# A change to a kernel

A Trainium2 kernel in raw Bass. Each change is traced through the code before it is run; then its result is given, and at the end why.

## The inputs

From the reference program:

~~~python
kernel_name = 'mk_gnn_ffn_d1_gnn_r32_d83b63'
~~~

The reference program's inputs, by name, type and shape:

~~~text
x: float32 [3125, 256]
src: int32 [53125]
dst: int32 [53125]
L0_gnn_W1: float32 [256, 256]
L0_gnn_b1: float32 [256]
L0_gnn_W2: float32 [256, 256]
L0_gnn_b2: float32 [256]
L0_gnn_W_ih: float32 [768, 256]
L0_gnn_b_ih: float32 [768]
L0_gnn_W_hh: float32 [768, 256]
L0_gnn_b_hh: float32 [768]
L0_ffn_Wg: float32 [256, 8]
L0_ffn_bg: float32 [8]
L0_ffn_bias: float32 [8]
L0_ffn_W1: float32 [8, 256, 512]
L0_ffn_b1: float32 [8, 512]
L0_ffn_W2: float32 [8, 512, 256]
L0_ffn_b2: float32 [8, 256]
~~~

## The kernel

This version passes the check below. Parts that the changes do not touch are left out, as marked.

~~~python
from contextlib import ExitStack
import concourse.bass as bass
from concourse import mybir
F32 = mybir.dt.float32
F32R = mybir.dt.float32r
F16 = mybir.dt.float16
F8 = mybir.dt.float8e4
I32 = mybir.dt.int32
U16 = mybir.dt.uint16
U32 = mybir.dt.uint32
ALU = mybir.AluOpType
ACT = mybir.ActivationFunctionType
AX = mybir.AxisListType
P = 128
N = 3125
D = 256
E = 53125
STEPS = 6
DT = D // P
NT = (N + P - 1) // P
NPAD = NT * P
TAIL = N - (NT - 1) * P
# ... lines 23 to 27 left out
WIN_COL = [t * P for t in WIN_T0]
WIN_LEN = [n * P for n in WIN_TILES]
WIN_LEN[-1] = N + N % 2 - WIN_COL[-1]
SW = 16
# ... lines 32 to 43 left out
USES = (NT + 1) // 2
USE_WIN = [max(w for w in range(NW) if WIN_T0[w] <= min(2 * u + 1, NT - 1)) for u in range(USES)]
EARLY = max(u for u in range(USES) if USE_WIN[u] < NW - 1) + 1
FILL_A = sum(USE_WIN[u] < 3 for u in range(USES))
FILL_B = sum(USE_WIN[u] < 5 for u in range(USES))
GATE_OPS = 9
# ... lines 50 to 61 stand in the diff
def gnn_ffn(nc, x, src, dst, W1, b1, W2, b2, W_ih, b_ih, W_hh, b_hh, Wg, bg, bias, F1, fb1, F2, fb2, out):
    stack = ExitStack()
    with stack:
        sems = {}
        def sem(name):
            if name not in sems:
                sems[name] = stack.enter_context(nc.semaphore(name))
            return sems[name]
        def allocator(scope):
            return lambda name, shape, dt: scope.enter_context(nc.sbuf_tensor(name, shape, dt))
# ... lines 72 to 77 stand in the diff
        gnn = ExitStack()
        gb = allocator(gnn)
        w1t = [gb(f"w1t_{p}", [P, DT, D], F32R) for p in ("hi", "lo")]
        wct = [gb(f"wct_{p}", [P, DT, G3], F32R) for p in ("hi", "lo")]
        wht = [gb(f"wht_{p}", [P, DT, G3], F32R) for p in ("hi", "lo")]
        b1_rows = gb("b1_rows", [P, D], F32R)
# ... lines 84 to 112 left out
        bb = allocator(bs)
# ... lines 114 to 121 left out
        turn_row = bb("turn_row", [P, TURN_SLOTS], F32)
        iota_key = bb("iota_key", [P, NT * SW], F16)
        iota_row = bb("iota_row", [P, P], F16)
        slice_off = bb("slice_off", [P, NSL], F32)
        hot_key = [bb(f"hot_key{s}", [P, NT * SW], F16) for s in range(2 * SLOTS)]
        hot_row = [bb(f"hot_row{s}", [P, P], F16) for s in range(2 * SLOTS)]
# ... lines 128 to 133 stand in the diff
        bnd = bb("bnd", [P, 2, 2], F32)
        small = bb("small", [P, 16], F32)
        smalli = bb("smalli", [P, 16], I32)
        b1_col = bb("b1_col", [P, DT], F32)
        b2_col = bb("b2_col", [P, DT], F32)
        bih_col = bb("bih_col", [P, GT], F32)
# ... lines 140 to 157 left out
        gate_z = ss("gate_z", [P, 512], F32)
        x_new = ss("x_new", [P, DT, 512], F32)
        steps.close()
        adj_scope.close()
# ... lines 162 to 175 stand in the diff
        expo2 = nb("expo2", [P, NT], F32)
        norm2.close()
        gate = ExitStack()
        tb = allocator(gate)
# ... lines 180 to 208 stand in the diff
        block = stack.enter_context(nc.Block())
        exact_sum = picked[:, 0, 0:NT * SW]
        exact_part = [trash[i] for i in range(2)]
        EXACT_STORED = 32 * NSL + 1
# ... lines 213 to 219 left out
        def _(sp):
# ... lines 221 to 223 left out
            for buf, inp in ((e_src, src), (e_dst, dst)):
                sp.dma_start(buf[:, 0:full // P, :], inp[0:full * P].rearrange("(g p e) -> p g e", p=P, e=P)).then_inc(sem("edges"), 16)
                sp.dma_start(buf[0:rest, full // P, :], inp[full * P:(full + rest) * P].rearrange("(p e) -> p e", e=P)).then_inc(sem("edges"), 16)
# ... lines 227 to 231 left out
            sp.dma_start(win[:], W_ih.rearrange("(t p) i -> p t i", p=P)).then_inc(inputs, 16)
            sp.dma_start(whn[:], W_hh.rearrange("(t p) i -> p t i", p=P)).then_inc(inputs, 16)
            for buf, inp in ((b1_col, b1), (b2_col, b2), (bih_col, b_ih), (bhh_col, b_hh)):
                sp.dma_start(buf[:], inp.rearrange("(t p) -> p t", p=P), allow_slow_non_contiguous=True).then_inc(inputs, 16)
# ... lines 236 to 241 stand in the diff
            sp.dma_start(bound_row[:], bound_dram.rearrange("(a p) b -> a (p b)", a=1)).then_inc(sem("bound_in"), 16)
            slow = if_slow(sp)
            with sp.If(slow > 0):
                with sp.Fori(0, NSL) as sl:
                    c0 = sp.snap(sl * SW)
# ... lines 247 to 251 left out
                def load_planes(w):
                    n, c0 = WIN_LEN[w], WIN_COL[w]
                    for i in range(2):
                        sp.dma_start(planes[:, i, :, 0:n], plane_dram[i][:, :, c0:c0 + n]).then_inc(sem("planes_in"), 16)
# ... lines 256 to 262 left out
                        load_planes((w + 1) % NW)
                for w in range(NW - 1):
                    sp.wait_ge(sem("msg_sums"), half(STEPS - 1, w, 2))
                    load_planes(w + 1)
# ... lines 267 to 327 stand in the diff
            pool.affine_select(out=ident[:], in_=ident[:], compare_op=ALU.not_equal, fill=1.0, base=0,
                               pattern=[[-1, P]], channel_multiplier=1).then_inc(sem("ident_ready"), 1)
            pool.iota(chunk_id[:], [[1, CG * P]], base=0, channel_multiplier=0, allow_small_or_imprecise_dtypes=True).then_inc(sem("iotas"), 1)
            pool.iota(slice_id[:], [[P, 2]], base=0, channel_multiplier=1, allow_small_or_imprecise_dtypes=True).then_inc(sem("iotas"), 1)
            pool.iota(iota_key[:], [[1, NT * SW]], base=0, channel_multiplier=0, allow_small_or_imprecise_dtypes=True).then_inc(sem("iotas"), 1)
            pool.iota(iota_row[:], [[1, P]], base=0, channel_multiplier=0, allow_small_or_imprecise_dtypes=True).then_inc(sem("iotas"), 1)
            pool.iota(slice_off[:], [[KEY, NSL]], base=0, channel_multiplier=0, allow_small_or_imprecise_dtypes=True).then_inc(sem("iotas"), 1)
            pool.iota(slot_id[:], [[1, SLOTS]], base=0, channel_multiplier=0, allow_small_or_imprecise_dtypes=True).then_inc(sem("iotas"), 1)
            pool.iota(part_id[:], [[P, CG]], base=0, channel_multiplier=1, allow_small_or_imprecise_dtypes=True).then_inc(sem("iotas"), 1)
            pool.memset(minus_exact[:], -float(EXACT8)).then_inc(sem("stage_free"), 2)
            pool.memset(expo[:], -0.5).then_inc(sem("p0"), 1)
            pool.wait_ge(sem("p0"), 2)
            pool.wait_ge(sem("var_ready"), 1)
            pool.tensor_tensor(rstd[:], rstd[:], expo[:], ALU.pow).then_inc(sem("rstd_ready"), 1)
            with pool.Fori(0, TURNS) as i:
                for b in range(GROUP):
                    if b % 2:
                        pool.wait_ge(sem("stage_full"), GROUP * i + (b + 5))
                        pool.tensor_copy(adj[:].bitcast(U32)[:, :, bass.ds(i * (GROUP * SW // 4) + (b - 1) * SW // 4, 2 * SW // 4)],
                                         stage[b // 2][:].bitcast(U32)).then_inc(sem("stage_free"), 1)
            slow = if_slow(pool)
            with pool.If(slow > 0):
                with pool.Fori(0, NSL) as sl:
                    pool.wait_ge(sem("exact_hi"), sl + 2)
                    pool.tensor_tensor(exact_part[1][:], exact_sum, exact_part[0][:], ALU.subtract).then_inc(sem("exact_split"), 1)
            pool.wait_ge(sem("state_lo"), NW * (STEPS + 1))
            pool.memset(x1[:, NT - 1, :], 0.0).then_inc(sem("x1_clear"), 1)
            pool.memset(expo2[:], -0.5).then_inc(sem("p0"), 1)
# ... lines 356 to 363 stand in the diff
                return [w[:, k, e, :] for w in f1w]
            return [w[:, 2 * (k - DT):2 * (k - DT) + 2, e, :] for w in f2w]
        @block.vector
        def _(dve):
            chain = [0]
            def link(ins):
                chain[0] += 1
                ins.then_inc(sem("dve_prep"), 1)
                dve.wait_ge(sem("dve_prep"), chain[0])
# ... lines 373 to 382 left out
            v.tensor_reduce(lim[:, 0, :], e_f[2][:], AX.X, ALU.min).then_inc(sem("lims"), 1)
            v.tensor_reduce(lim[:, 1, :], e_f[2][:], AX.X, ALU.max).then_inc(sem("lims"), 1)
# ... lines 385 to 396 left out
            dve.wait_ge(sem("iotas"), 7)
# ... lines 398 to 426 left out
            v.tensor_scalar(rstd[:], mv[:, :, 1], 1e-5, None, ALU.add).then_inc(sem("var_ready"), 1)
# ... lines 428 to 457 left out
            v.tensor_tensor(w1t[1][:], bank[4][:].rearrange("p (t j) -> p t j", t=DT), w1t[0][:].bitcast(F32), ALU.subtract).then_inc(sem("w_lo"), 1)
# ... lines 459 to 461 left out
            v.tensor_tensor(b1_rows[32:33, :], bank[5][32:33, 0:D], b1_rows[32:33, :].bitcast(F32), ALU.subtract).then_inc(sem("b1_done"), 1)
# ... lines 463 to 466 left out
            for j in range(4):
                t, c = j // 2, j % 2
                dve.wait_ge(sem("w_hi"), 2 + j)
                v.tensor_tensor(wht[1][:, t, c * 384:(c + 1) * 384], bank[j % 2][:, 0:384],
                                wht[0][:, t, c * 384:(c + 1) * 384].bitcast(F32), ALU.subtract).then_inc(sem("w_lo"), 1)
# ... lines 472 to 491 left out
            for u in range(USES):
                m = min(2, NT - 2 * u) * P
                dve.wait_ge(sem("xt_hi"), u + 1)
# ... lines 495 to 497 left out
                ins.then_inc(*((sem("xt_lo"), 1) if u < USES - 1 else (sem("state_lo"), NW)))
            dve.wait_ge(sem("slot_tables"), 1)
            with dve.Fori(0, TURNS) as i:
                dve.wait_ge(sem("hots_full"), GROUP * i + GROUP)
                v.tensor_copy(turn_row[:], slot_row[:].rearrange("p a b -> p (a b)")[:, bass.ds(i * TURN_SLOTS, TURN_SLOTS)])
                v.tensor_copy(turn_key[:], slot_key[:].rearrange("p a b -> p (a b)")[:, bass.ds(i * TURN_SLOTS, TURN_SLOTS)]).then_inc(sem("turn_key"), 1)
# ... lines 504 to 522 left out
            with dve.If(slow > 0):
# ... lines 524 to 526 left out
                with dve.Fori(0, NSL) as sl:
                    first = dve.value_load(bound_row[0:1, bass.ds(2 * sl, 1)], min_val=0, max_val=NCH)
                    end = dve.value_load(bound_row[0:1, bass.ds(2 * sl + 1, 1)], min_val=0, max_val=NCH)
                    with dve.Fori(first, end) as c:
                        dve.wait_ge(sem("chunk_used"), dve.snap(taken) + 1)
                        v.tensor_scalar(hot_row[0][:], iota_row[:], row_t[:, bass.ds(c, 1)], None, ALU.is_equal)
                        v.tensor_scalar(hot_key[0][:], iota_key[:], slice_off[:, bass.ds(sl, 1)], key_t[:, bass.ds(c, 1)],
                                        ALU.add, ALU.is_equal).then_inc(sem("chunk_hot"), 1)
# ... lines 535 to 555 left out
            def gates(s, w, f):
                n, c0 = WIN_LEN[w], WIN_COL[w]
# ... lines 558 to 587 left out
            def state_lo(s, w):
                n, c0 = WIN_LEN[w], WIN_COL[w]
# ... lines 590 to 594 left out
            with dve.Fori(0, STEPS) as s:
# ... lines 596 to 603 left out
                for u in range(FILL_A):
                    relu_lo(USES * s + USES + u, u)
                gates(s, NW - 1, 0)
                for u in range(FILL_A, FILL_B):
                    relu_lo(USES * s + USES + u, u)
                gates(s, NW - 1, 1)
# ... lines 610 to 616 stand in the diff
                m = min(2, NT - 2 * u)
                dve.wait_ge(sem("rows"), u + 1)
                xs = x1[:, 2 * u:2 * u + m, :].rearrange("p t d -> p (t d)")
                v.tensor_tensor(xs, xs, bank[u % 2][:, 0:m * D], ALU.add).then_inc(sem("x1_sum"), 1)
            dve.wait_ge(sem("x1_sum"), USES)
# ... lines 622 to 627 left out
            v.tensor_scalar(rstd2[:], mv2[:, :, 1], 1e-5, None, ALU.add).then_inc(sem("var_ready"), 1)
            dve.wait_ge(sem("rstd_ready"), 2)
            dve.wait_ge(sem("x1_out"), 16)
            for t in range(NT):
                v.tensor_scalar(x1[:, t, :], x1[:, t, :], mv2[:, t, 0:1], rstd2[:, t:t + 1], ALU.subtract, ALU.mult)\
                 .then_inc(sem("x1_norm"), 1)
            for u in range(USES):
                m = min(2, NT - 2 * u) * P
                dve.wait_ge(sem("x2t_hi"), u + 1)
                v.tensor_tensor(x_lo[:, :, 2 * P * u:2 * P * u + m],
                                bank[2 + u % 2][:, 0:DT * m].rearrange("p (t n) -> p t n", t=DT),
                                x_hi[:, :, 2 * P * u:2 * P * u + m].bitcast(F32), ALU.subtract).then_inc(sem("x2t_lo"), 1)
            dve.wait_ge(sem("gate_in"), 64)
            dve.wait_ge(sem("x2t_lo"), USES)
# ... lines 642 to 650 stand in the diff
            def over_experts(k):
                return top[:, k, :].rearrange("p (t a) -> p t a", a=1).broadcast_to([P, NT, NX])
            link(v.tensor_tensor(logit[:], lg, bg_b[:, 0:1, :].broadcast_to([P, NT, NX]), ALU.add))
            link(v.tensor_tensor(logit[:], logit[:], bg_b[:, 1:2, :].broadcast_to([P, NT, NX]), ALU.add))
            for k, hot_k in enumerate((hot1, hot2)):
                link(v.tensor_reduce(top[:, k, :], logit[:], AX.X, ALU.max))
                link(v.tensor_tensor(cand[:], logit[:], over_experts(k), ALU.is_equal))
                link(v.tensor_scalar(cand[:], cand[:], float(-NX), float(NX), ALU.mult, ALU.add))
                link(v.tensor_tensor(cand[:], cand[:], eid[:], ALU.add))
                link(v.tensor_reduce(top[:, 4, :], cand[:], AX.X, ALU.min))
                link(v.tensor_tensor(hot_k[:], eid[:], over_experts(4), ALU.is_equal))
                if k == 0:
# ... lines 663 to 704 stand in the diff
            act.wait_ge(sem("w_tr"), 1)
            a.activation(w1t[0][:], bank[4][:].rearrange("p (t j) -> p t j", t=DT), ACT.Copy).then_inc(sem("w_hi"), 1)
            for j in range(4):
                t, c = j // 2, j % 2
                act.wait_ge(sem("w_tr"), 7 + j)
                a.activation(wht[0][:, t, c * 384:(c + 1) * 384], bank[j % 2][:, 0:384], ACT.Copy).then_inc(sem("w_hi"), 1)
            for j in range(4):
                t, c = j // 2, j % 2
                act.wait_ge(sem("wc_scaled"), 1 + j)
                a.activation(wct[0][:, t, c * 384:(c + 1) * 384], e_f[2][:].rearrange("p g e -> p (g e)")[:, 0:384], ACT.Copy).then_inc(sem("w_hi"), 1)
            for u in range(USES):
                m = min(2, NT - 2 * u) * P
                act.wait_ge(sem("xt"), u + 1)
                a.activation(x_hi[:, :, 2 * P * u:2 * P * u + m], bank[6 + u % 2][:, 0:DT * m].rearrange("p (t n) -> p t n", t=DT),
                             ACT.Copy).then_inc(sem("xt_hi"), 1)
            with act.Fori(0, TURNS) as i:
                for b in range(GROUP):
# ... lines 722 to 726 left out
                    a.activation(stage[b // 2][:, :, (b % 2) * SW:(b % 2 + 1) * SW], bank[b][:, 0:NT * SW].rearrange("p (q c) -> p q c", c=SW),
                                 ACT.Copy, saturate=False).then_inc(sem("stage_full"), 1)
            slow = if_slow(act)
            with act.If(slow > 0):
                with act.Fori(0, NSL) as sl:
# ... lines 732 to 734 left out
                    a.activation(exact_part[0][:], bank[0][:, 0:NT * SW], ACT.Copy).then_inc(sem("exact_hi"), 1)
# ... lines 736 to 743 left out
            def msg_hi(s, w):
# ... lines 745 to 747 left out
                for f in range(DT):
                    act.wait_ge(sem("msg_sums"), half(s, w, f) + 1)
                    a.activation(m_hi[:, f, 0:n], bank[2 * (w % 2) + f][:, 0:n], ACT.Copy).then_inc(sem("msg_hi"), 1)
            def gates(s, w, f):
# ... lines 752 to 755 left out
                a.activation(gate_a[:, 0:n], gate_a[:, 0:n], ACT.Sigmoid, bias=gate_bias[:, f:f + 1]).then_inc(sem("gate_acts"), 1)
                act.wait_ge(sem("gate_ops"), theirs + 2)
                a.activation(gate_z[:, 0:n], gate_z[:, 0:n], ACT.Sigmoid, bias=gate_bias[:, 2 + f:3 + f]).then_inc(sem("gate_acts"), 1)
                act.wait_ge(sem("gate_ops"), theirs + 5)
                a.activation(gate_a[:, 0:n], gate_a[:, 0:n], ACT.Tanh, bias=gate_bias[:, 4 + f:5 + f]).then_inc(sem("gate_acts"), 1)
            def state_hi(s, w):
                n, c0 = WIN_LEN[w], WIN_COL[w]
                act.wait_ge(sem("gate_ops"), half(s, w, 2) * GATE_OPS + LEAD)
                a.activation(x_hi[:, :, c0:c0 + n], x_new[:, :, 0:n], ACT.Copy).then_inc(sem("state_hi"), 1)
# ... lines 765 to 782 left out
            for u in range(USES):
                m = min(2, NT - 2 * u) * P
                act.wait_ge(sem("x2t"), u + 1)
                a.activation(x_hi[:, :, 2 * P * u:2 * P * u + m], bank[2 + u % 2][:, 0:DT * m].rearrange("p (t n) -> p t n", t=DT),
                             ACT.Copy).then_inc(sem("x2t_hi"), 1)
            act.wait_ge(sem("top_diff"), 1)
            a.activation(top[:, 2, :], top[:, 2, :], ACT.Exp).then_inc(sem("top_exp"), 1)
            for c in range(CHUNKS):
                act.wait_ge(sem(f"chunk_in{c % 4}"), 16 * (c // 4 + 1))
                hi, lo = chunk_dst(c)
# ... lines 793 to 817 stand in the diff
            pe.wait_ge(sem("ident_ready"), 1)
            pe.wait_ge(sem("keys"), 1)
            for g in range(CG):
                for i in range(2):
                    last = nc.tensor.transpose(bank[i][:, g * P:(g + 1) * P], e_f[i][:, g, :], ident[:])
# ... lines 823 to 882 left out
            for u in range(USES):
                m = min(2, NT - 2 * u)
                pe.wait_ge(sem("x_norm"), 2 * u + m)
                if u >= 2:
                    pe.wait_ge(sem("xt_lo"), u - 1)
# ... lines 888 to 894 left out
            for name, n in (("stage_full", 4), ("hot_free", 2), ("hots_full", GROUP)):
                mm(bank[5][:, 0:2], ones_h[:], ones_h[:, 0:2], start=True, stop=True).then_inc(sem(name), n)
            with pe.Fori(0, TURNS) as i:
                for b in range(GROUP):
# ... lines 899 to 904 left out
                    mm(bank[5][:, 0:2], ones_h[:], ones_h[:, 0:2], start=True, stop=True).then_inc(sem("hot_free"), 1)
# ... lines 906 to 915 left out
            mm(bank[3][0:1, 0:1], more[:, SL_T + 1:SL_T + 2], ones_f[:, 0:1], start=True, stop=True).then_inc(sem("slow_sum"), 1)
            pe.wait_ge(sem("deg_done"), NW)
            slow = if_slow(pe)
            with pe.If(slow > 0):
                for name in ("exact_stored", "exact_hi", "chunk_used"):
                    mm(bank[5][:, 0:2], ones_h[:], ones_h[:, 0:2], start=True, stop=True).then_inc(sem(name), 1)
# ... lines 922 to 924 left out
                with pe.Fori(0, NSL) as sl:
# ... lines 926 to 929 left out
                    with pe.Fori(first, end) as c:
                        pe.wait_ge(sem("chunk_hot"), pe.snap(taken) + 1)
# ... lines 932 to 934 left out
                    mm(bank[5][:, 0:2], ones_h[:], ones_h[:, 0:2], start=True, stop=True).then_inc(sem("exact_full"), 1)
# ... lines 936 to 945 left out
            def relu_sum(t, u):
                m = min(2, NT - 2 * u)
                if not isinstance(t, int) or u >= 2:
                    pe.wait_ge(sem("relu_lo"), USES * t + max(u - 1, 0))
# ... lines 950 to 960 left out
            def messages(s, w, f, q0, q1, exact):
                n, c0 = WIN_LEN[w], WIN_COL[w]
# ... lines 963 to 972 left out
            def gates(s, w, f):
                n, c0 = WIN_LEN[w], WIN_COL[w]
# ... lines 975 to 994 left out
            def all_steps(exact):
                with pe.Fori(0, STEPS) as s:
                    for u in range(FILL_B, EARLY):
                        relu_sum(s, u)
                    pe.wait_ge(sem("relu_lo"), USES * s + EARLY)
# ... lines 1000 to 1004 left out
                    pe.wait_ge(sem("relu_lo"), USES * s + USES)
# ... lines 1006 to 1024 left out
            pe.wait_ge(sem("ident_r"), 1)
            pe.wait_ge(sem("relu_lo"), USES * STEPS + FILL_B)
# ... lines 1027 to 1037 left out
            for u in range(USES):
                m = min(2, NT - 2 * u)
                pe.wait_ge(sem("x1_norm"), 2 * u + m)
                if u >= 2:
                    pe.wait_ge(sem("x2t_lo"), u - 1)
                for t in range(DT):
                    for k in range(m):
                        last = nc.tensor.transpose(bank[2 + u % 2][:, (t * m + k) * P:(t * m + k + 1) * P],
                                                   x1[:, 2 * u + k, t * P:(t + 1) * P], ident[:])
                last.then_inc(sem("x2t"), 1)
# ... lines 1048 to 1111 stand in the diff
    import numpy as _np
    import concourse.bacc as _bacc
    from concourse.bass_utils import run_bass_kernel_spmd as _run
    nc = _bacc.Bacc("TRN2", target_bir_lowering=False, num_devices=1)
# ... lines 1116 to 1124 left out
~~~

## The check

Each version is built for the chip and then run in the instruction-level simulator with its race detector on. The run must end, and the outputs must be finite and agree with the reference within bounds. A version can fail by a data race, a semaphore race, a deadlock, NaN or inf, wrong values, a read of memory that it has not written, or a refusal by the build. The simulator fills memory that was never written with NaN and refuses most reads of bytes that still belong to an earlier tile. The race detector takes semaphore waits and drains, with what follows from them, as order. Queue order serves between TensorE's matmuls and transposes, except in the row-tile case below; on another engine it does not order a compute instruction's write after an earlier compute instruction's read, whatever the distance. It also counts as data races, when nothing orders them, two engines on one PSUM bank and 32-partition quadrant, reads included; two matmuls from different row tiles of one tiling mode into one bank and quadrant; and two Pool instructions in which different Q7 cores both read or both write the same 16 partitions, the cores being counted from each operand's start partition. A wait on an engine's compute instruction covers its earlier compute instructions. Most reads of SBUF or PSUM bytes last written under another tensor's name are refused, padding included.

## Change 1, to the kernel above

~~~diff
--- before.py
+++ after.py
@@ -50,12 +50,11 @@
 NX = 8
 HID = 512
 HT = HID // P
-FW = 448
-FN = (N + FW - 1) // FW
-PIECES = 4
-FP = FW // PIECES
-FLAST = N - (FN - 1) * FW - (PIECES - 1) * FP
-COMB_BANK = (0, 1, 2, 3, 6, 7, 5)
+TILE = 512
+TT = TILE // P
+MAX_TILES = (2 * N + NX * (TILE - 1)) // TILE
+SLOT_ROWS = (MAX_TILES + 1) * TILE
+OUT_TILES = 5
 BLOCKS = NX * HT
 CHUNKS = 2 * DT * NX
 LEAD = 6
@@ -72,6 +71,26 @@
         sb = allocator(stack)
         bank = [stack.enter_context(nc.psum_tensor(f"bank{i}", [P, 512], F32)) for i in range(8)]
         ident = sb("ident", [P, P], F32)
+        tile_scope = ExitStack()
+        ab = allocator(tile_scope)
+        raw_scope = ExitStack()
+        raw = [allocator(raw_scope)(f"raw{i}", [P, HID], F32) for i in range(4)]
+        raw_scope.close()
+        h_hi = ab("h_hi", [P, HT, TILE], F32R)
+        h_lo = ab("h_lo", [P, HT, TILE], F32R)
+        act_h = [ab(f"act_h{i}", [P, TILE], F32) for i in range(2)]
+        slot_x = ab("slot_x", [P, TT, D], F32)
+        slot_y = ab("slot_y", [P, TT, D], F32)
+        xt_hi = ab("xt_hi", [P, DT, TILE], F32R)
+        xt_lo = ab("xt_lo", [P, DT, TILE], F32R)
+        out_bias = ab("out_bias", [P, NX, D], F32)
+        eid = ab("eid", [P, NT, NX], F32)
+        logit = ab("logit", [P, NT, NX], F32)
+        cand = ab("cand", [P, NT, NX], F32)
+        hot1 = ab("hot1", [P, NT, NX], F32)
+        hot2 = ab("hot2", [P, NT, NX], F32)
+        chosen = ab("chosen", [P, NT, NX], F16)
+        tile_scope.close()
         x_hi = sb("x_hi", [P, DT, NPAD], F32R)
         x_lo = sb("x_lo", [P, DT, NPAD], F32R)
         slow_flag = sb("slow_flag", [1, 1], I32)
@@ -128,6 +147,7 @@
         stage = [bb(f"stage{i}", [P, NT, 2 * SW], F8) for i in range(2)]
         trash = [bb(f"trash{i}", [P, NT * SW], F16) for i in range(GROUP)]
         over = bb("over", [P, NSL], F32)
+        zero_rows = bb("zero_rows", [P, D], F32)
         bound_row = bb("bound_row", [1, 2 * 2 * P], I32)
         bound = bb("bound", [P, 2, 2], I32)
         slice_id = bb("slice_id", [P, 2], F32)
@@ -162,14 +182,19 @@
         gnn.close()
         ffn = ExitStack()
         fb = allocator(ffn)
+        final = ExitStack()
+        y_pair = allocator(final)("y_pair", [P, NT, 2, D], F32)
+        final.close()
         f1w = [fb(f"f1w_{p}", [P, DT, NX, HID], F32R) for p in ("hi", "lo")]
         f2w = [fb(f"f2w_{p}", [P, HT, NX, D], F32R) for p in ("hi", "lo")]
-        ident_r = fb("ident_r", [P, P], F32R)
+        x1 = fb("x1", [P, NT, D], F32)
         hid_bias = fb("hid_bias", [P, BLOCKS], F32)
-        out_bias = fb("out_bias", [NX, D], F32)
+        top = fb("top", [P, 6, NT], F32)
+        slot_of = fb("slot_of", [P, 2, NT], U32)
+        tiles_of = fb("tiles_of", [P, NX + 1], I32)
         norm2 = ExitStack()
         nb = allocator(norm2)
-        x1 = nb("x1", [P, NT, D], F32)
+        ident_r = nb("ident_r", [P, P], F32R)
         st2 = nb("st2", [P, NT, 6], F32)
         mv2 = nb("mv2", [P, NT, 2], F32)
         rstd2 = nb("rstd2", [P, NT], F32)
@@ -180,29 +205,17 @@
         wg = tb("wg", [P, DT, NX], F32)
         wg_r = [tb(f"wg_{p}", [P, DT, NX], F32R) for p in ("hi", "lo")]
         bg_b = tb("bg_b", [P, 2, NX], F32)
-        eid = tb("eid", [P, NT, NX], F32)
-        logit = tb("logit", [P, NT, NX], F32)
-        cand = tb("cand", [P, NT, NX], F32)
-        hot1 = tb("hot1", [P, NT, NX], F32)
-        hot2 = tb("hot2", [P, NT, NX], F32)
-        top = tb("top", [P, 6, NT], F32)
-        comb_t = tb("comb_t", [NX, NPAD], F32)
         hid_bias_rows = tb("hid_bias_rows", [BLOCKS, P], F32)
-        raw = [tb(f"raw{i}", [P, HID], F32) for i in range(4)]
+        all_ones = tb("all_ones", [P, P], F16)
+        before = tb("before", [P, P], F16)
+        valid = tb("valid", [P, 2], F32)
+        room = tb("room", [P, 2, NX], F32)
+        roomi = tb("roomi", [P, NX], I32)
         gate.close()
-        hb_ = ExitStack()
-        hb = allocator(hb_)
-        act_h = [hb(f"act_h{i}", [P, FW], F32) for i in range(2)]
-        h_hi = [hb(f"h_hi{i}", [P, FW], F32R) for i in range(2)]
-        h_lo = [hb(f"h_lo{i}", [P, FW], F32R) for i in range(2)]
-        comb_b = [hb(f"comb_b{i}", [P, FW], F32) for i in range(4)]
-        comb_w = hb("comb_w", [NX, FW], F32)
-        y_t = hb("y_t", [P, DT, FW], F32)
-        y_rows = hb("y_rows", [FP, PIECES, D], F32)
-        hb_.close()
         ffn.close()
         x1_dram = nc.dram_tensor("x1_scratch", (NPAD, D), F32, kind="Internal").ap()
-        comb_dram = nc.dram_tensor("comb_scratch", (NX, NPAD), F32, kind="Internal").ap()
+        slot_in = nc.dram_tensor("slot_in", (SLOT_ROWS, D), F32, kind="Internal").ap()
+        slot_out = nc.dram_tensor("slot_out", (SLOT_ROWS, D), F32, kind="Internal").ap()
         plane_dram = [nc.dram_tensor(f"plane_scratch{i}", (P, NT, ACOLS), F16, kind="Internal").ap() for i in range(2)]
         bound_dram = nc.dram_tensor("bound_scratch", (2 * P, 2), I32, kind="Internal").ap()
         inputs = sem("inputs")
@@ -236,6 +249,10 @@
             sp.wait_ge(sem("xa_clear"), 1)
             sp.dma_start(xa[:, 0:NT - 1, :], x[0:(NT - 1) * P, :].rearrange("(t p) d -> p t d", p=P)).then_inc(sem("x_in"), 16)
             sp.dma_start(xa[0:TAIL, NT - 1, :], x[(NT - 1) * P:N, :]).then_inc(sem("x_in"), 16)
+            sp.wait_ge(sem("zero_rows"), 1)
+            for buf in (slot_in, slot_out):
+                sp.dma_start(buf.rearrange("(t p) d -> p t d", p=P),
+                             zero_rows[:].rearrange("p (a d) -> p a d", a=1).broadcast_to([P, SLOT_ROWS // P, D])).then_inc(sem("slots_zero"), 16)
             sp.wait_ge(sem("bound_col"), 1)
             sp.dma_start(bound_dram.rearrange("(t p) b -> p t b", p=P), bound[:]).then_inc(sem("bound_out"), 16)
             sp.wait_ge(sem("bound_out"), 16)
@@ -267,61 +284,55 @@
             sp.wait_ge(sem("x1_clear"), 1)
             sp.dma_start(x1[:, 0:NT - 1, :], x[0:(NT - 1) * P, :].rearrange("(t p) d -> p t d", p=P)).then_inc(sem("x_again"), 16)
             sp.dma_start(x1[0:TAIL, NT - 1, :], x[(NT - 1) * P:N, :]).then_inc(sem("x_again"), 16)
-            sp.dma_start(out_bias[:], fb2[:]).then_inc(sem("out_bias_in"), 16)
             sp.wait_ge(sem("x1_sum"), USES)
             sp.dma_start(x1_dram.rearrange("(t p) d -> p t d", p=P), x1[:]).then_inc(sem("x1_out"), 16)
-            sp.wait_ge(sem("x2t"), USES)
+            sp.wait_ge(sem("x1_norm"), NT)
             sp.dma_start(wg[:], Wg.rearrange("(t p) e -> p t e", p=P)).then_inc(sem("gate_in"), 16)
             sp.dma_start(bg_b[:, 0, :], bg.rearrange("(a e) -> a e", a=1).broadcast_to([P, NX])).then_inc(sem("gate_in"), 16)
             sp.dma_start(bg_b[:, 1, :], bias.rearrange("(a e) -> a e", a=1).broadcast_to([P, NX])).then_inc(sem("gate_in"), 16)
             sp.dma_start(hid_bias_rows[:], fb1.rearrange("e (t p) -> (e t) p", p=P)).then_inc(sem("gate_in"), 16)
+            sp.wait_ge(sem("logits"), 1)
+            for e in range(NX):
+                sp.dma_start(out_bias[:, e, :], fb2[e:e + 1, :].broadcast_to([P, D])).then_inc(sem("out_bias_in"), 16)
             for c in range(CHUNKS):
                 e, k = c // 4, c % 4
                 if c >= 4:
                     sp.wait_ge(sem("chunk_lo"), c - 3)
-                if c == CHUNKS // 2:
-                    sp.wait_ge(sem("comb_sb"), 1)
-                    sp.dma_start(comb_dram[:], comb_t[:]).then_inc(sem("comb_out"), 16)
                 if k < DT:
                     sp.dma_start(raw[c % 4][:], F1[e, k * P:(k + 1) * P, :]).then_inc(sem(f"chunk_in{c % 4}"), 16)
                 else:
                     h0 = (k - DT) * 2 * P
                     sp.dma_start(raw[c % 4][:].rearrange("p (t d) -> p t d", t=2),
                                  F2[e, h0:h0 + 2 * P, :].rearrange("(t p) d -> p t d", p=P)).then_inc(sem(f"chunk_in{c % 4}"), 16)
-            sp.wait_ge(sem("chunk_lo"), CHUNKS)
-            sp.wait_ge(sem("comb_out"), 16)
-            def load_comb(e, c0):
-                sp.dma_start(comb_b[e % 4][:], comb_dram[e:e + 1, bass.ds(c0, FW)].broadcast_to([P, FW]))\
-                  .then_inc(sem(f"comb_in{e % 4}"), 16)
-            for e in range(4):
-                load_comb(e, 0)
-            def load_rows(w):
-                sp.dma_start(comb_w[:], comb_dram[:, bass.ds(w * FW, FW)]).then_inc(sem("comb_w_in"), 16)
-                sp.dma_start(y_rows[:], x1_dram[bass.ds(w * FW, FW), :].rearrange("(j p) d -> p j d", p=FP)).then_inc(sem("x1_in"), 16)
-            def feed(w, experts):
-                for e in experts:
-                    sp.wait_ge(sem("h_scaled"), BLOCKS * w + HT * (e + 1))
-                    n = e + 4
-                    load_comb(n % NX, (w + n // NX) * FW)
-                sp.wait_ge(sem("y_ready"), (PIECES // 2) * (w + 1))
-            load_rows(0)
-            with sp.Fori(0, FN - 1) as w:
-                feed(w, range(NX))
-                sp.dma_start(out[bass.ds(w * FW, FW), :].rearrange("(j p) d -> p j d", p=FP), y_rows[:]).then_inc(sem("y_stored"), 16)
-                sp.wait_ge(sem("y_stored"), 16 * (w + 1))
-                load_rows(w + 1)
-            feed(FN - 1, range(NX - 4))
-            r0 = (FN - 1) * FW
-            r1 = r0 + (PIECES - 1) * FP
-            sp.dma_start(out[r0:r1, :].rearrange("(j p) d -> p j d", p=FP), y_rows[:, 0:PIECES - 1, :]).then_inc(sem("y_stored"), 16)
-            sp.dma_start(out[r1:N, :], y_rows[0:FLAST, PIECES - 1, :]).then_inc(sem("y_stored"), 16)
-            sp.wait_ge(sem("y_stored"), 16 * (FN + 1))
+            sp.wait_ge(sem("scattered"), 16 * 2 * NT)
+            def load_tile(r0):
+                sp.dma_start(slot_x[:], slot_in[bass.ds(r0, TILE), :].rearrange("(j p) d -> p j d", p=P)).then_inc(sem("tile_in"), 16)
+            load_tile(0)
+            sp.dma_start(x1[:], x1_dram.rearrange("(t p) d -> p t d", p=P)).then_inc(sem("x1_in"), 16)
+            tiles = sp.value_load(tiles_of[0:1, NX:NX + 1], min_val=0, max_val=MAX_TILES)
+            with sp.Fori(0, tiles) as t:
+                r0 = sp.snap(t * TILE)
+                r1 = sp.snap(t * TILE + TILE)
+                sp.wait_ge(sem("tile_turned"), t + 1)
+                load_tile(r1)
+                sp.wait_ge(sem("y_ready"), 2 * t + 4)
+                sp.dma_start(slot_out[bass.ds(r0, TILE), :].rearrange("(j p) d -> p j d", p=P), slot_y[:]).then_inc(sem("y_stored"), 16)
+            for g in range(NT // OUT_TILES):
+                t0, t1 = g * OUT_TILES, (g + 1) * OUT_TILES
+                sp.wait_ge(sem("summed"), t1)
+                if t1 < NT:
+                    sp.dma_start(out[t0 * P:t1 * P, :].rearrange("(t p) d -> p t d", p=P), x1[:, t0:t1, :]).then_inc(sem("stored"), 16)
+                else:
+                    sp.dma_start(out[t0 * P:(t1 - 1) * P, :].rearrange("(t p) d -> p t d", p=P), x1[:, t0:t1 - 1, :]).then_inc(sem("stored"), 16)
+                    sp.dma_start(out[(t1 - 1) * P:N, :], x1[0:TAIL, t1 - 1, :]).then_inc(sem("stored"), 16)
+            sp.wait_ge(sem("stored"), 16 * (NT // OUT_TILES + 1))
         INPUTS = 16 * 8
         @block.gpsimd
         def _(pool):
             pool.memset(ones_f[:], 1.0).then_inc(sem("ones_ready"), 1)
             pool.memset(e_src[:], -1).then_inc(sem("edges_clear"), 1)
             pool.memset(e_dst[:], 0).then_inc(sem("edges_clear"), 1)
+            pool.memset(zero_rows[:], 0.0).then_inc(sem("zero_rows"), 1)
             pool.memset(xa[:, NT - 1, :], 0.0).then_inc(sem("xa_clear"), 1)
             pool.memset(ident[:], 0.0).then_inc(sem("p0"), 1)
             pool.wait_ge(sem("p0"), 1)
@@ -356,8 +367,32 @@
             pool.wait_ge(sem("p0"), 3)
             pool.wait_ge(sem("var_ready"), 2)
             pool.tensor_tensor(rstd2[:], rstd2[:], expo2[:], ALU.pow).then_inc(sem("rstd_ready"), 1)
-            pool.wait_ge(sem("x2t"), USES)
+            pool.wait_ge(sem("logits"), 1)
             pool.iota(eid[:], [[0, NT], [1, NX]], base=0, channel_multiplier=0, allow_small_or_imprecise_dtypes=True).then_inc(sem("iotas"), 1)
+            pool.memset(before[:], 1.0)
+            pool.memset(all_ones[:], 1.0)
+            pool.memset(valid[:], 1.0).then_inc(sem("p0"), 1)
+            pool.wait_ge(sem("p0"), 4)
+            pool.affine_select(out=before[:], in_=before[:], compare_op=ALU.is_gt, fill=0.0, base=0,
+                               pattern=[[1, P]], channel_multiplier=-1).then_inc(sem("iotas"), 1)
+            pool.affine_select(out=valid[:], in_=valid[:], compare_op=ALU.is_gt, fill=0.0, base=TAIL,
+                               pattern=[[0, 2]], channel_multiplier=-1).then_inc(sem("iotas"), 1)
+            pool.wait_ge(sem("slots_zero"), 32)
+            pool.wait_ge(sem("slot_of"), 1)
+            for t in range(NT):
+                n = TAIL if t == NT - 1 else P
+                for k in range(2):
+                    pool.indirect_dma_start(slot_in[:], bass.IndirectOffsetOnAxis(ap=slot_of[0:n, k, t:t + 1], axis=0),
+                                            x1[0:n, t, :], None).then_inc(sem("scattered"), 16)
+            tiles = pool.value_load(tiles_of[0:1, NX:NX + 1], min_val=0, max_val=MAX_TILES)
+            pool.wait_ge(sem("y_stored"), tiles * 16 + 1)
+            pool.tensor_copy(valid[:, 1:2], valid[:, 0:1]).then_inc(sem("experts_done"), 1)
+            pool.wait_ge(sem("experts_done"), 1)
+            for t in range(NT):
+                n = TAIL if t == NT - 1 else P
+                for k in range(2):
+                    pool.indirect_dma_start(y_pair[0:n, t, k, :], None, slot_out[:],
+                                            bass.IndirectOffsetOnAxis(ap=slot_of[0:n, k, t:t + 1], axis=0)).then_inc(sem(f"gathered{t // 2}"), 16)
         def chunk_dst(c):
             e, k = c // 4, c % 4
             if k < DT:
@@ -610,7 +645,6 @@
                 state_lo(s, NW - 1)
             dve.wait_ge(sem("state_lo"), NW * (STEPS + 1))
             dve.wait_ge(sem("relu_lo"), USES * STEPS + FILL_B)
-            link(v.tensor_copy(ident_r[:], ident[:]))
             v.tensor_copy(ident_r[:], ident[:]).then_inc(sem("ident_r"), 1)
             dve.wait_ge(sem("x_again"), 32)
             for u in range(USES):
@@ -642,9 +676,9 @@
             link(v.tensor_copy(wg_r[0][:], wg[:]))
             v.tensor_tensor(wg_r[1][:], wg[:], wg_r[0][:].bitcast(F32), ALU.subtract).then_inc(sem("wg_split"), 1)
             dve.wait_ge(sem("hid_bias_t"), 1)
-            link(v.tensor_copy(hid_bias[:], bank[5][:, 0:BLOCKS]))
+            v.tensor_copy(hid_bias[:], bank[5][:, 0:BLOCKS]).then_inc(sem("hid_bias_sb"), 1)
             dve.wait_ge(sem("logits"), 1)
-            dve.wait_ge(sem("iotas"), 8)
+            dve.wait_ge(sem("iotas"), 10)
             lg = bank[4][:, 0:NT * NX].rearrange("p (t e) -> p t e", e=NX)
             def over_tiles(row):
                 return row[:].rearrange("p (a e) -> p a e", a=1).broadcast_to([P, NT, NX])
@@ -663,42 +697,73 @@
                     link(v.tensor_scalar(cand[:], hot_k[:], -3.0e38, None, ALU.mult))
                     link(v.tensor_tensor(logit[:], logit[:], cand[:], ALU.add))
             v.tensor_tensor(top[:, 2, :], top[:, 1, :], top[:, 0, :], ALU.subtract).then_inc(sem("top_diff"), 1)
+            link(v.tensor_scalar(hot1[:, NT - 1, :], hot1[:, NT - 1, :], valid[:, 0:1], None, ALU.mult))
+            link(v.tensor_scalar(hot2[:, NT - 1, :], hot2[:, NT - 1, :], valid[:, 0:1], None, ALU.mult))
+            v.tensor_tensor(chosen[:], hot1[:], hot2[:], ALU.add).then_inc(sem("chosen"), 1)
             dve.wait_ge(sem("top_exp"), 1)
             link(v.tensor_scalar(top[:, 3, :], top[:, 2, :], 1.0, None, ALU.add))
             link(v.reciprocal(top[:, 4, :], top[:, 3, :]))
             link(v.tensor_tensor(top[:, 5, :], top[:, 2, :], top[:, 4, :], ALU.mult))
-            link(v.tensor_tensor(hot1[:], hot1[:], over_experts(4), ALU.mult))
-            link(v.tensor_tensor(hot2[:], hot2[:], over_experts(5), ALU.mult))
-            v.tensor_tensor(hot1[:], hot1[:], hot2[:], ALU.add).then_inc(sem("combine"), 1)
+            dve.wait_ge(sem("earlier"), 1)
+            per = bank[6][:, 0:2 * NT * NX].rearrange("p (i t e) -> p i t e", i=2, e=NX)
+            link(v.memset(cand[:, 0, :], 0.0))
+            for t in range(1, NT):
+                link(v.tensor_tensor(cand[:, t, :], cand[:, t - 1, :], per[:, 1, t - 1, :], ALU.add))
+            link(v.tensor_tensor(room[:, 0, :], cand[:, NT - 1, :], per[:, 1, NT - 1, :], ALU.add))
+            link(v.tensor_scalar(room[:, 0, :], room[:, 0, :], float(TILE - 1), None, ALU.add))
+            link(v.tensor_copy(roomi[:], room[:, 0, :]))
+            link(v.tensor_scalar(tiles_of[:, 0:NX], roomi[:], TILE.bit_length() - 1, None, ALU.arith_shift_right))
+            link(v.tensor_copy(room[:, 0, :], tiles_of[:, 0:NX]))
+            link(v.tensor_reduce(room[:, 1, NX - 1:NX], room[:, 0, :], AX.X, ALU.add))
+            v.tensor_copy(tiles_of[:, NX:NX + 1], room[:, 1, NX - 1:NX]).then_inc(sem("tiles_of"), 1)
+            link(v.memset(room[:, 1, 0:1], 0.0))
+            for e in range(1, NX):
+                link(v.scalar_tensor_tensor(room[:, 1, e:e + 1], room[:, 0, e - 1:e], float(TILE), room[:, 1, e - 1:e], ALU.mult, ALU.add))
+            link(v.tensor_tensor(cand[:], cand[:], per[:, 0], ALU.add))
+            link(v.tensor_tensor(cand[:], cand[:], room[:, 1:2, :].broadcast_to([P, NT, NX]), ALU.add))
+            for k, hot_k in enumerate((hot1, hot2)):
+                link(v.tensor_tensor(logit[:], hot_k[:], cand[:], ALU.mult))
+                link(v.tensor_reduce(top[:, k, :], logit[:], AX.X, ALU.add))
+            v.tensor_copy(slot_of[:], top[:, 0:2, :]).then_inc(sem("slot_of"), 1)
             for c in range(CHUNKS):
                 dve.wait_ge(sem("chunk_hi"), c + 1)
                 hi, lo = chunk_dst(c)
                 src_ = raw[c % 4][:] if c % 4 < DT else raw[c % 4][:].rearrange("p (t d) -> p t d", t=2)
                 v.tensor_tensor(lo, src_, hi.bitcast(F32), ALU.subtract).then_inc(sem("chunk_lo"), 1)
-                if c == 3:
-                    dve.wait_ge(sem("comb_tr"), (NT + 3) // 4)
-                    for g in range((NT + 3) // 4):
-                        n = min(4, NT - 4 * g) * P
-                        c0 = 0 if g < 6 else P
-                        last = v.tensor_copy(comb_t[:, g * 512:g * 512 + n], bank[COMB_BANK[g]][0:NX, c0:c0 + n])
-                    last.then_inc(sem("comb_sb"), 1)
+            def split_tile(turn):
+                dve.wait_ge(sem("xt_hi2"), turn)
+                for f in range(DT):
+                    v.tensor_tensor(xt_lo[:, f, :], bank[4 + f][:], xt_hi[:, f, :].bitcast(F32), ALU.subtract).then_inc(sem("xt_split"), 1)
             dve.wait_ge(sem("chunk_lo"), CHUNKS)
-            dve.wait_ge(sem("comb_out"), 16)
-            with dve.Fori(0, FN) as w:
-                for i in range(BLOCKS):
-                    n = BLOCKS * w + i
-                    b, e = i % 2, i // HT
-                    if i % HT == 0:
-                        dve.wait_ge(sem(f"comb_in{e % 4}"), 32 * w + 16 * (e // 4 + 1))
-                    dve.wait_ge(sem("h_relu"), n + 1)
-                    v.tensor_tensor(act_h[b][:], act_h[b][:], comb_b[e % 4][:], ALU.mult).then_inc(sem("h_scaled"), 1)
-                    dve.wait_ge(sem("h_hi"), n + 1)
-                    v.tensor_tensor(h_lo[b][:], act_h[b][:], h_hi[b][:].bitcast(F32), ALU.subtract).then_inc(sem("h_lo"), 1)
-                dve.wait_ge(sem("x1_in"), 16 * (w + 1))
-                for j in range(PIECES // 2):
-                    dve.wait_ge(sem("y_turned"), (PIECES // 2) * w + j + 1)
-                    ys = y_rows[:, 2 * j:2 * j + 2, :].rearrange("p t d -> p (t d)")
-                    v.tensor_tensor(ys, ys, bank[6 + j][0:FP, :], ALU.add).then_inc(sem("y_ready"), 1)
+            dve.wait_ge(sem("out_bias_in"), 16 * NX)
+            split_tile(1)
+            done = dve.alloc_register("dve_tiles")
+            dve.reg_mov(done, 0)
+            for e in range(NX):
+                tiles = dve.value_load(tiles_of[0:1, e:e + 1], min_val=0, max_val=MAX_TILES)
+                with dve.Fori(0, tiles):
+                    n = dve.snap(done)
+                    for h in range(HT):
+                        i = e * HT + h
+                        dve.wait_ge(sem("h_hi"), HT * n + (h + 1))
+                        v.tensor_scalar(act_h[h % 2][:], bank[h][:], hid_bias[:, i:i + 1], 0.0, ALU.add, ALU.max).then_inc(sem("h_relu"), 1)
+                        dve.wait_ge(sem("h_relu"), HT * n + (h + 1))
+                        v.tensor_tensor(h_lo[:, h, :], act_h[h % 2][:], h_hi[:, h, :].bitcast(F32), ALU.subtract).then_inc(sem("h_lo"), 1)
+                    split_tile(n + 2)
+                    dve.wait_ge(sem("y_stored"), 16 * n + 1)
+                    for j in range(2):
+                        dve.wait_ge(sem("y_sums"), 2 * n + (j + 3))
+                        v.tensor_tensor(slot_y[:, 2 * j:2 * j + 2, :], bank[6 + j][:].rearrange("p (t d) -> p t d", t=2),
+                                        out_bias[:, e:e + 1, :].broadcast_to([P, 2, D]), ALU.add).then_inc(sem("y_ready"), 1)
+                    dve.reg_add(done, done, 1)
+            dve.wait_ge(sem("x1_in"), 16)
+            for t in range(NT):
+                m = TAIL if t == NT - 1 else P
+                if t % 2 == 0:
+                    dve.wait_ge(sem(f"gathered{t // 2}"), 32 * min(2, NT - t))
+                v.scalar_tensor_tensor(x1[0:m, t, :], y_pair[0:m, t, 0, :], top[0:m, 4, t:t + 1], x1[0:m, t, :], ALU.mult, ALU.add).then_inc(sem("first_summed"), 1)
+                dve.wait_ge(sem("first_summed"), t + 1)
+                v.scalar_tensor_tensor(x1[0:m, t, :], y_pair[0:m, t, 1, :], top[0:m, 5, t:t + 1], x1[0:m, t, :], ALU.mult, ALU.add).then_inc(sem("summed"), 1)
         @block.scalar
         def _(act):
             a = nc.scalar
@@ -793,25 +858,26 @@
                 src_ = raw[c % 4][:] if c % 4 < DT else raw[c % 4][:].rearrange("p (t d) -> p t d", t=2)
                 a.activation(hi, src_, ACT.Copy).then_inc(sem("chunk_hi"), 1)
             act.wait_ge(sem("chunk_lo"), CHUNKS)
-            act.wait_ge(sem("comb_out"), 16)
-            with act.Fori(0, FN) as w:
-                for i in range(BLOCKS + 1):
-                    n = BLOCKS * w + i
-                    if i < BLOCKS:
-                        act.wait_ge(sem("h_sums"), n + 1)
-                        if i >= 2:
-                            act.wait_ge(sem("h_lo"), BLOCKS * w + (i - 1))
-                        a.activation(act_h[i % 2][:], bank[i % 4][:, 0:FW], ACT.Relu, bias=hid_bias[:, i:i + 1]).then_inc(sem("h_relu"), 1)
-                    if i >= 1:
-                        b = (i - 1) % 2
-                        act.wait_ge(sem("h_scaled"), n)
-                        if i >= 3:
-                            act.wait_ge(sem("y_sums"), BLOCKS * w + (i - 2))
-                        a.activation(h_hi[b][:], act_h[b][:], ACT.Copy).then_inc(sem("h_hi"), 1)
-                act.wait_ge(sem("y_full"), w + 1)
+            def tile_hi(turn):
+                act.wait_ge(sem("tile_turned"), turn)
                 for f in range(DT):
-                    last = a.activation(y_t[:, f, :], bank[4 + f][:, 0:FW], ACT.Copy)
-                last.then_inc(sem("y_t"), 1)
+                    last = a.activation(xt_hi[:, f, :], bank[4 + f][:], ACT.Copy)
+                last.then_inc(sem("xt_hi2"), 1)
+            tile_hi(1)
+            act.wait_ge(sem("tiles_of"), 1)
+            done = act.alloc_register("act_tiles")
+            act.reg_mov(done, 0)
+            for e in range(NX):
+                tiles = act.value_load(tiles_of[0:1, e:e + 1], min_val=0, max_val=MAX_TILES)
+                with act.Fori(0, tiles):
+                    n = act.snap(done)
+                    act.wait_ge(sem("y_sums"), 2 * n + 2)
+                    for h in range(HT):
+                        i = e * HT + h
+                        act.wait_ge(sem("h_sums"), HT * n + (h + 1))
+                        a.activation(h_hi[:, h, :], bank[h][:], ACT.Relu, bias=hid_bias[:, i:i + 1]).then_inc(sem("h_hi"), 1)
+                    tile_hi(n + 2)
+                    act.reg_add(done, done, 1)
         @block.tensor
         def _(pe):
             mm = nc.tensor.matmul
@@ -1048,64 +1114,56 @@
             pe.wait_ge(sem("x2t_lo"), USES)
             pe.wait_ge(sem("wg_split"), 1)
             nc.tensor.transpose(bank[5][:, 0:BLOCKS], hid_bias_rows[:], ident[0:BLOCKS, 0:BLOCKS]).then_inc(sem("hid_bias_t"), 1)
-            first_mm = True
             for t in range(NT):
                 for k in range(DT):
                     for xs in (x_hi, x_lo):
                         for ws in wg_r:
                             last = mm(bank[4][:, t * NX:(t + 1) * NX], xs[:, k, t * P:(t + 1) * P], ws[:, k, :],
-                                      start=first_mm, stop=True, skip_group_check=True)
-                            first_mm = False
+                                      start=t == 0 and k == 0 and xs is x_hi and ws is wg_r[0], stop=True, skip_group_check=True)
             last.then_inc(sem("logits"), 1)
-            pe.wait_ge(sem("combine"), 1)
-            for g in range((NT + 3) // 4):
-                o = bank[COMB_BANK[g]]
-                for k in range(min(4, NT - 4 * g)):
-                    c = k if g < 6 else 1
-                    last = nc.tensor.transpose(o[0:NX, c * P:(c + 1) * P], hot1[:, 4 * g + k, :], ident[:])
-                last.then_inc(sem("comb_tr"), 1)
-            pe.wait_ge(sem("comb_sb"), 1)
-            pe.wait_ge(sem("out_bias_in"), 16)
-            with pe.Fori(0, FN) as w:
-                c0 = pe.snap(w * FW)
-                for i in range(BLOCKS + 2):
-                    if i < BLOCKS:
-                        e, h = i // HT, i % HT
-                        if h == 0:
-                            pe.wait_ge(sem("chunk_lo"), 4 * e + DT)
-                        if i >= 4:
-                            pe.wait_ge(sem("h_relu"), BLOCKS * w + (i - 3))
+            pe.wait_ge(sem("chosen"), 1)
+            sel = chosen[:].rearrange("p t e -> p (t e)")
+            mm(bank[6][:, 0:NT * NX], before[:], sel, start=True, stop=True, skip_group_check=True)
+            mm(bank[6][:, NT * NX:2 * NT * NX], all_ones[:], sel, start=False, stop=True, skip_group_check=True).then_inc(sem("earlier"), 1)
+            def turn_tile(turn):
+                pe.wait_ge(sem("tile_in"), 16 * turn)
+                for f in range(DT):
+                    for j in range(TT):
+                        last = nc.tensor.transpose(bank[4 + f][:, j * P:(j + 1) * P], slot_x[:, j, f * P:(f + 1) * P], ident[:])
+                last.then_inc(sem("tile_turned"), 1)
+            pe.wait_ge(sem("hid_bias_sb"), 1)
+            pe.wait_ge(sem("slot_of"), 1)
+            for name, n in (("h_lo", HT), ("y_sums", 2), ("y_ready", 2), ("y_stored", 1)):
+                mm(bank[5][:, 0:2], all_ones[:], before[:, 0:2], start=True, stop=True).then_inc(sem(name), n)
+            turn_tile(1)
+            done = pe.alloc_register("pe_tiles")
+            pe.reg_mov(done, 0)
+            pe.wait_ge(sem("chunk_lo"), CHUNKS)
+            for e in range(NX):
+                tiles = pe.value_load(tiles_of[0:1, e:e + 1], min_val=0, max_val=MAX_TILES)
+                with pe.Fori(0, tiles):
+                    n = pe.snap(done)
+                    pe.wait_ge(sem("xt_split"), 2 * n + 2)
+                    for h in range(HT):
+                        pe.wait_ge(sem("h_lo"), HT * n + (h + 1))
                         k = 0
                         for t in range(DT):
-                            for xs, ws in ((x_hi, f1w[0]), (x_lo, f1w[0]), (x_hi, f1w[1])):
-                                last = mm(bank[i % 4][:, 0:FW], ws[:, t, e, h * P:(h + 1) * P], xs[:, t, bass.ds(c0, FW)],
-                                          start=k == 0, stop=k == 5)
+                            for xs, ws in ((xt_hi, f1w[0]), (xt_lo, f1w[0]), (xt_hi, f1w[1])):
+                                last = mm(bank[h][:], ws[:, t, e, h * P:(h + 1) * P], xs[:, t, :], start=k == 0, stop=k == 5)
                                 k += 1
                         last.then_inc(sem("h_sums"), 1)
-                    if i >= 2:
-                        j = i - 2
-                        e, h = j // HT, j % HT
-                        if h == 0:
-                            pe.wait_ge(sem("chunk_lo"), 4 * e + 4)
-                        pe.wait_ge(sem("h_lo"), BLOCKS * w + j + 1)
-                        for f in range(DT):
-                            k = 0
-                            for hs, ws in ((h_hi, f2w[0]), (h_lo, f2w[0]), (h_hi, f2w[1])):
-                                last = mm(bank[4 + f][:, 0:FW], ws[:, h, e, f * P:(f + 1) * P], hs[j % 2][:],
-                                          start=j == 0 and k == 0, stop=False)
-                                k += 1
-                        last.then_inc(sem("y_sums"), 1)
-                pe.wait_ge(sem("comb_w_in"), 16 * (w + 1))
-                for f in range(DT):
-                    last = mm(bank[4 + f][:, 0:FW], out_bias[:, f * P:(f + 1) * P], comb_w[:], start=False, stop=True)
-                last.then_inc(sem("y_full"), 1)
-                pe.wait_ge(sem("y_t"), w + 1)
-                for j in range(PIECES):
-                    for f in range(DT):
-                        last = nc.tensor.transpose(bank[6 + j // 2][0:FP, (j % 2) * D + f * P:(j % 2) * D + (f + 1) * P],
-                                                   y_t[:, f, j * FP:(j + 1) * FP], ident[:])
-                    if j % 2:
-                        last.then_inc(sem("y_turned"), 1)
+                    turn_tile(n + 2)
+                    pe.wait_ge(sem("y_ready"), 2 * n + 2)
+                    for j in range(TT):
+                        for h in range(HT):
+                            if j == 0:
+                                pe.wait_ge(sem("h_lo"), HT * n + (HT + h + 1))
+                            for k, (hs, ws) in enumerate(((h_hi, f2w[0]), (h_lo, f2w[0]), (h_hi, f2w[1]))):
+                                last = mm(bank[6 + j // 2][:, (j % 2) * D:(j % 2 + 1) * D], hs[:, h, j * P:(j + 1) * P], ws[:, h, e, :],
+                                          start=j % 2 == 0 and h == 0 and k == 0, stop=True, skip_group_check=True)
+                        if j % 2:
+                            last.then_inc(sem("y_sums"), 1)
+                    pe.reg_add(done, done, 1)
 _INS = ["x", "src", "dst"] + ["L0_gnn_" + n for n in ("W1", "b1", "W2", "b2", "W_ih", "b_ih", "W_hh", "b_hh")] \
     + ["L0_ffn_" + n for n in ("Wg", "bg", "bias", "W1", "b1", "W2", "b2")]
 def kernel(**inputs):
~~~

### Trace

1. Diff in order.
   - Constants: the FW windows go; TILE = 512, TT = 4, MAX_TILES = (6250 + 4088)//512 = 20 and SLOT_ROWS = 21*512 = 10752 arrive.
   - `tile_scope` is placed ahead of `x_hi`/`x_lo` and closed. `zero_rows` [P, 256] F32 joins `bb`.
   - `x1` and `top` move into `ffn`, where `slot_of` and `tiles_of` are new, `ident_r` moves to `norm2`, and `y_pair` lies over `f1w`.
   - SP: zero fill of `slot_in`/`slot_out` (`slots_zero`), later gate loads, tile loop, final stores.
   - Pool: `zero_rows` memset, masks, scatter, gather.
   - DVE: slot numbering, `split_tile`, relu, sums. ACT: `tile_hi`, `h_hi`.
   - PE: counting matmuls in bank 6, priming, turned tiles in banks 4/5, hidden sums in 0-3, y in 6/7.

2. Does `tile_scope` stay inside x_hi + x_lo? h_hi 8192, h_lo 8192, act_h 4096, slot_x, slot_y, xt_hi and xt_lo at 4096 each, out_bias 8192, five [25, 8] F32 tables 4000, chosen 400: 49456 bytes against 51200. Every new writer (`eid` iota, `logit`, raw loads, `out_bias`) follows `logits`, after the last PE read of x_hi/x_lo. `raw` is 4*2048 = 8192, exactly `h_hi`. ACT writes h_hi after `act.wait_ge(sem("chunk_lo"), CHUNKS)`. Closed.

3. The gate scope lies over `ident_r`, `mv2` and `rstd2`. SP loads `wg` after `x1_norm` = 25. DVE reached x1_norm through `rows` and `rstd_ready`, so the PE reads of ident_r and the pow are past. Gate tables come to about 1.4 KB and norm2 to 1512 bytes. `before` and `valid` are written after `logits`. The removed second copy of ident_r carried nothing else.

4. Space at the end, in bytes: ident 512, x 51200, f1w 65536, f2w 65536, x1 25600, hid_bias 128, top 600, slot_of 200, tiles_of 36, norm2 1512. That is 210860 plus small padding and the flag, against about 208 KiB. It fits as far as printed. `bb` grows by 1024; its total has lines left out.

5. Slot arithmetic. `before` keeps j - p > 0, so lhsT[p, j] counts lower partitions. `per[:, 1]` holds tile totals and `cand` their prefix. Its first matmul has start=True and the second start=False on other columns of bank 6, which finds clear bits and overwrites. Tiles = (count + 511) >> 9. Row 53 and later of the last tile are cleared by `valid`. PE waits `slot_of` before reusing bank 6. `iotas` is 7 + 3 = 10, and p0 goes 3, 4. `hot1`, `cand` and `room` are chained by `link`. Values look right.

6. Tile loop, n = 0. Primes: h_lo 4, y_sums 2, y_ready 2, y_stored 1. PE waits xt_split 2, then h_lo 1..4, and fills banks 0-3. ACT waits y_sums 2 and h_sums 1. DVE waits h_hi 1, so ACT and DVE never overlap on bank 0. PE turns tile 2 into banks 4/5 after both splits, which follow both ACT reads. For y, PE waits h_lo 5..8 and y_ready 2; DVE waits y_sums 3 and 4.
   At n = 1, PE wants h_lo 5 for bank 0, which is tile 0's first lo. ACT wants y_sums 4 before overwriting h_hi. SP waits y_ready 4 before its first store. A middle trip n = 9 has DVE waiting y_stored 145 = 16*9 + 1.
   Last trip, n = 19 at most: SP loads rows 10240..10751, inside 10752. No cycle.

7. Is act_h overwritten under a read? At h = 2 act_h[0] is rewritten. DVE already waited on `h_relu` for h = 1, an instruction behind the h = 0 subtraction, and that wait covers it. Across trips, the wait on h = 3 covers h = 2. Closed.

8. Scatter and gather. SP waits scattered 16*50 before reading slot_in and before reloading x1. Pool waits y_stored 16*tiles + 1 before overwriting f1w with y_pair; that chain runs through y_ready and y_sums to PE's last f1w read. Each `gathered` semaphore wants 64 for four DMAs, 32 for the last. Rows 0:53 are the only ones read in tile 24.

9. `zero_rows`. Writer: `pool.memset(zero_rows[:], 0.0).then_inc(sem("zero_rows"), 1)`. Readers: two SP DMAs of 10752 KiB each, `.then_inc(sem("slots_zero"), 16)`. Who waits for those reads before the bytes are reused? `bb` belongs to the graph-building scope. The name slots_zero is new, so unchanged left-out lines cannot wait on it. Its only wait is Pool's `pool.wait_ge(sem("slots_zero"), 32)`, after `logits`, before the scatter.

10. Are those bytes reused before that point? `ffn` starts where the gnn buffers started, and f1w + f2w + x1 span 156672 bytes behind x_lo, almost to the end of SBUF. `bb` buffers lie behind the gnn weights and within that span unless they sit in the last few KB. So x1's load (`sp.wait_ge(sem("x1_clear"), 1)`) or the ACT and DVE chunk splits write over zero_rows. The x1 load waits state_lo and Pool's memset. The chunk splits wait chunk_in, top_diff and chunk_hi. None of these reaches slots_zero; Pool's wait releases only scattered, which SP consumes after all chunks are issued. The step buffers may reuse the bytes even earlier, with their layout left out.

11. Does a later DMA's completion cover it? SP later waits `bound_out`, issued behind the fills. The Trainium skill's DMA page says completion is not FIFO per issuing engine and that two DMAs through one engine are not ordered. Long real time between fill and overwrite is not order either. The read of zero_rows and the later write stay unordered.

12. Weighing: arithmetic, counts and tile hand-offs close. The open place is the fill source, read by DMAs that nobody awaits before its storage goes to later tensors. The values would probably be right in time, so a race report is the expected first failure. What remains uncertain is whether the detector grants order between DMAs of one queue, and the exact placement of zero_rows.

Verdict before the run: it fails with a data race (chance of passing: 33 in 100).

### Result

The version passed the check.

## Why change 1 passed

A near version failed with a semaphore race:

~~~text
SemaphoreRace: DVE (I-2964) waits for semaphore $149 gathered0 >= 32, which can be met by Pool (I-587) (incremented it to 16), Pool (I-590) (incremented it to 32) and also by Pool (I-611) (incremented it to 48), Pool (I-614) (incremented it to 64): on hardware the wait may pass after either.
~~~

From that version to this one:

~~~diff
--- before.py
+++ after.py
@@ -209,5 +209,5 @@
         all_ones = tb("all_ones", [P, P], F16)
         before = tb("before", [P, P], F16)
-        valid = tb("valid", [P, 1], F32)
+        valid = tb("valid", [P, 2], F32)
         room = tb("room", [P, 2, NX], F32)
         roomi = tb("roomi", [P, NX], I32)
@@ -377,5 +377,5 @@
                                pattern=[[1, P]], channel_multiplier=-1).then_inc(sem("iotas"), 1)
             pool.affine_select(out=valid[:], in_=valid[:], compare_op=ALU.is_gt, fill=0.0, base=TAIL,
-                               pattern=[[0, 1]], channel_multiplier=-1).then_inc(sem("iotas"), 1)
+                               pattern=[[0, 2]], channel_multiplier=-1).then_inc(sem("iotas"), 1)
             pool.wait_ge(sem("slots_zero"), 32)
             pool.wait_ge(sem("slot_of"), 1)
@@ -387,5 +387,5 @@
             tiles = pool.value_load(tiles_of[0:1, NX:NX + 1], min_val=0, max_val=MAX_TILES)
             pool.wait_ge(sem("y_stored"), tiles * 16 + 1)
-            pool.memset(valid[:], 0.0).then_inc(sem("experts_done"), 1)
+            pool.tensor_copy(valid[:, 1:2], valid[:, 0:1]).then_inc(sem("experts_done"), 1)
             pool.wait_ge(sem("experts_done"), 1)
             for t in range(NT):
@@ -393,5 +393,5 @@
                 for k in range(2):
                     pool.indirect_dma_start(y_pair[0:n, t, k, :], None, slot_out[:],
-                                            bass.IndirectOffsetOnAxis(ap=slot_of[0:n, k, t:t + 1], axis=0)).then_inc(sem(f"gathered{t % 4}"), 16)
+                                            bass.IndirectOffsetOnAxis(ap=slot_of[0:n, k, t:t + 1], axis=0)).then_inc(sem(f"gathered{t // 2}"), 16)
         def chunk_dst(c):
             e, k = c // 4, c % 4
@@ -760,5 +760,6 @@
             for t in range(NT):
                 m = TAIL if t == NT - 1 else P
-                dve.wait_ge(sem(f"gathered{t % 4}"), 32 * (t // 4 + 1))
+                if t % 2 == 0:
+                    dve.wait_ge(sem(f"gathered{t // 2}"), 32 * min(2, NT - t))
                 v.scalar_tensor_tensor(x1[0:m, t, :], y_pair[0:m, t, 0, :], top[0:m, 4, t:t + 1], x1[0:m, t, :], ALU.mult, ALU.add).then_inc(sem("first_summed"), 1)
                 dve.wait_ge(sem("first_summed"), t + 1)
~~~

The final gathers could most easily have broken. The near version used `sem(f"gathered{t % 4}")` for tiles 0 and 4 alike. DVE's first wait was `gathered0 >= 32`, and the message shows increments to 16 and 32, then to 48 and 64. The latter are likely tile 4's two DMAs, since the message names no tiles. Nothing makes Pool hold them back until DVE has passed the wait, or orders them after the two increments that the wait counts.

Here `gathered{t // 2}` gives tiles 0 and 1 one semaphore with four increments of 16. DVE waits `32 * min(2, NT - t)`, which is 64, before reading either tile. Tile 24 alone uses `gathered12`, and its two DMAs total the awaited 32. Every wait is therefore the semaphore's final count, so no other increment can stand in.

The rule comes from the message. The Trainium skill's DMA page supports it: DMAs in flight on one semaphore can fill an earlier DMA's count, while the full total means that all data landed.

The other long-lived hand-offs also close: `scattered` is awaited at its total of 16*50, and each slot store is held behind `y_stored`. The fills from `zero_rows` drew no report, though only Pool waits for `slots_zero`.

The trace in hindsight. The forecast was wrong. Steps 9 to 11 made the source of `slots_zero` a race. Step 10 placed an overwrite without a full layout. Step 11 denied that SP's wait on `bound_out`, a DMA issued behind the fills, covers their read of `zero_rows`. Within one ring, a later packet's write comes after an earlier packet's read, and SP runs `sp.wait_ge(sem("bound_out"), 16)` on a DMA issued after both fills. That likely supplied the order; no run shows the pair.

The passing version keeps this place. The skill page says a later DMA's completion does not prove an earlier one complete on the engines that the later one does not use. The reuse needs only the fills' reads to be done, which holds ring by ring wherever the later DMA completes on every ring that the fills used; a simulator's pass alone does not settle it for a chip; not run there. Long elapsed time is no guarantee either.

Step 8 gave the right counts, "64 for four DMAs, 32 for the last", but did not say why they matter: they are totals. It left untested whether a later gather could satisfy an earlier wait, the fault that the near version had. Its numbers and those of steps 2, 4 and 6 hold on recount.

To carry over. When several DMAs in flight share a semaphore, check that each wait asks for the total of all increments that can arrive before it passes, except those ordered after the ones it counts. For a DMA source whose bytes are reused, judge the detector's order and the chip's completion order separately.
